# A change to a kernel

A Trainium2 kernel in raw Bass. Each change is traced through the code before it is run; then its result is given, and at the end why.

## The inputs

From the reference program:

~~~python
kernel_name = 'mk_adaln_ffn_d1_seqx_r2_412dc3'
~~~

The reference program's inputs, by name, type and shape:

~~~text
x: float32 [32, 128, 512]
itok_B_0_63: int32 [32]
L0_cond_W: float32 [64, 512, 512]
L0_cond_b: float32 [64, 512]
L0_ffn_w_gate: float32 [1536, 512]
L0_ffn_w_up: float32 [1536, 512]
L0_ffn_w_down: float32 [512, 1536]
~~~

## The kernel

This version passes the check below. Parts that the changes do not touch are left out, as marked.

~~~python
from contextlib import ExitStack
import concourse.bass as bass
from concourse import mybir
B, S, H = 32, 128, 512
CATS = 64
INNER = 1536
BLOCK = 32
P = 128
CHUNK = 512
CHUNKS = B * S // CHUNK
BPC = CHUNK // S
KH = H // P
NT = INNER // P
ROW = NT * CHUNK
PIECE_TILES = 3
PIECE = PIECE_TILES * CHUNK
Q = NT // PIECE_TILES
PIECES = Q * CHUNKS
WCOLS = INNER * H // P
WBLOCKS = WCOLS // BLOCK
TILE_BLOCKS = 512 // BLOCK
SLICES = 3
WSLICES = WCOLS // 512
BANKS = 6
PASS1 = (6, 5, 6, 5, 6, 6, 0, 0)
LEAD = 8
RING = 4
SPILLED = 19
KEPT = PIECES - SPILLED
AHEAD = 6
PASS2 = {5: (0, 0, 3, 4), 6: (4, 4, 4, 4), 7: (4, 4, 1, 0)}
# ... lines 32 to 39 stand in the diff
TINY = 1e-12
ROUND = 1.5 * 2.0 ** 23
ROUND32 = ROUND * 32
RMAX = bass.bass_isa.ReduceOp.max
def adaln_ffn(nc, x, cats, cond_w, cond_b, w_gate, w_up, w_down, out):
# ... lines 45 to 47 left out
    gate_dram = nc.dram_tensor("gate_scratch", (PIECES, P, PIECE), f32, kind="Internal").ap()
    up_dram = nc.dram_tensor("up_scratch", (PIECES, P, PIECE), f32, kind="Internal").ap()
    prod_dram = nc.dram_tensor("product_scratch", (SPILLED, P, PIECE), f32, kind="Internal").ap()
    ctx = ExitStack()
    with ctx:
        arena = ctx.enter_context(nc.sbuf_tensor("arena", [P, 207 * 1024], mybir.dt.uint8))
        base = nc.sbuf_base - 207 * 1024
        def place(name, offset, shape, dt):
            return nc.alloc_sbuf_tensor_at(name, [P] + shape, dt, offset=base + offset)
        K = 1024
        wt_gate = place("wt_gate", 0, [2, KH, INNER], f16)
        prod_ring = place("prod_ring", 0, [RING, PIECE], f32)
        prod_kept = place("prod_kept", 24 * K, [KEPT - 2 * RING, PIECE], f32)
        cond_head = place("cond_head", 24 * K, [CHUNKS - 1, KH, CHUNK], f32)
        xq_head = place("xq_head", 24 * K, [CHUNKS - 1, KH, 2, CHUNK], f16)
        bias_rows = place("bias_rows", 80 * K, [H], f32)
        onehot = place("onehot", 82 * K, [B], f32)
        xcode = place("xcode", 84 * K, [KH * CHUNK], i16)
        wd_tile = place("wd_tile", 88 * K, [INNER], f32)
        ramp = place("ramp", 94 * K, [32], f32)
        ramp_turned = place("ramp_turned", 94 * K + 128, [32], f32)
        code = place("code", 80 * K, [2, PIECE], i16)
        sigq = place("sigq", 86 * K, [PIECE], u16)
        cmag = place("cmag", 89 * K, [2, PIECE], i16)
        act_codes = place("act_codes", 0, [PIECES, PIECE], i16)
        wt_up = place("wt_up", 96 * K, [2, KH, INNER], f16)
        wt_down = place("wt_down", 120 * K, [2, NT, H], f16)
        w_ring = place("w_ring", 96 * K, [BPC, KH, H], f32)
        x_ring = place("x_ring", 128 * K, [BPC, H], f32)
        xt = place("xt", 136 * K, [2, KH, S], f32)
        R = 144 * K
        wf = place("wf", R, [WSLICES, 512], f32)
        wparts = place("wparts", R + 24 * K, [WSLICES, 2, 512], f16)
        stage = place("stage", R + 36 * K, [2, PIECE_TILES, CHUNK], f32)
        gate_ring = place("gate_ring", R, [RING, PIECE], f32)
        sig = place("sig", R + 24 * K, [2, PIECE], f32)
        back_ring = place("back_ring", R, [AHEAD, PIECE], f32)
# ... lines 85 to 91 stand in the diff
        o_odd_head = place("o_odd_head", R + 44 * K, [Q // 2, 2, PIECE_TILES, CHUNK], f16)
        o_odd_tail = place("o_odd_tail", 0, [Q // 2, 2, PIECE_TILES, CHUNK], f16)
        gate_odd = place("gate_odd", R, [PIECE], f32)
        ocode = place("ocode", R + 6 * K, [2, PIECE], i16)
        sgn = place("sgn", R + 12 * K, [2, PIECE], i16)
        gate_even = place("gate_even", R + 30 * K, [PIECE], f32)
        x_res = place("x_res", R + 36 * K, [2, H], f32)
        y_out = place("y_out", R + 40 * K, [2, H], f32)
        C = R + 56 * K
        wstep = place("wstep", C, [3, WBLOCKS], f32)
        wrecip = place("wrecip", C + 2304, [3, WBLOCKS], f32)
        ident32 = place("ident32", C + 4608, [P], f32)
        ident16 = place("ident16", C + 5120, [P], f16)
# ... lines 105 to 115 left out
        assert C + 7136 <= 207 * K
        def cond_chunk_at(i):
            last = isinstance(i, int) and i == CHUNKS - 1
            return cond_last[:, 0:1, :, :] if last else cond_head[:, bass.ds(i, 1), :, :]
        def xq_at(i, part):
            last = isinstance(i, int) and i == CHUNKS - 1
            return xq_last[:, 0:1, :, part, :] if last else xq_head[:, bass.ds(i, 1), :, part, :]
        def act_piece(n):
            return act_codes[:, bass.ds(n, 1), :].rearrange("p a n -> p (a n)")
# ... lines 125 to 130 left out
        def back_slot(k):
            return (k + RING) % AHEAD
        def up_place(p):
            slot = UP_SLOTS[p]
            return up_ring[:, slot, :] if slot < AHEAD else up_extra[:, slot - AHEAD, :]
        def up_before(p):
            return max((i for i in range(p) if UP_SLOTS[i] == UP_SLOTS[p]), default=None)
# ... lines 138 to 146 stand in the diff
            if h == 0:
                return o_even[:, q, :, :, :]
            return o_odd_head[:, q, :, :, :] if q < Q // 2 else o_odd_tail[:, q - Q // 2, :, :, :]
        def stored(n, side):
            return 16 * (PIECES // 2 * side + Q // 2 * (n // Q) + n % Q // 2 + 1)
# ... lines 152 to 155 left out
        def due(count, at, of):
            return -(-(at + 1) * count // of) + -at * count // of
        names = iter(range(NS))
        def scalar_column():
            n = next(names)
            return scal[:, n:n + 1]
# ... lines 162 to 167 stand in the diff
            if r < 2:
                return psum[BPC + r][:, :]
            if r == 2:
                return wt_bank[:, :, :, :].rearrange("p h k n -> p (h k n)").bitcast(f32)
            return bias_bank[:, :]
        TURN_BANKS = (wt_bank, bias_bank, psum[5], psum[4], psum[3], psum[2])
        def turn_bank(n):
            bank = TURN_BANKS[n if n < len(TURN_BANKS) else n % 2]
            if bank is wt_bank:
                return wt_bank[:, :, :, :]
            return bank[:, :].bitcast(f16).rearrange("p (h k n) -> p h k n", h=2, k=KH)
        def sem(name):
            return ctx.enter_context(nc.semaphore(name))
# ... lines 181 to 191 left out
        wt_ready = [sem(f"wt_ready{n}") for n in range(SLICES)]
        wscale_ready = sem("wscale_ready")
# ... lines 194 to 198 left out
        tile_done, tile_copied, piece_maxed = sem("tile_done"), sem("tile_copied"), sem("piece_maxed")
        part_maxed = sem("part_maxed")
        stage_out = [sem(f"stage_out{n}") for n in range(2)]
        gate_in = [sem(f"gate_in{n}") for n in range(RING)]
        code_made, sig_made, sigq_made = sem("code_made"), sem("sig_made"), sem("sigq_made")
        neg_made, mag_vector, mag_scalar = sem("neg_made"), sem("mag_vector"), sem("mag_scalar")
        product_made = sem("product_made")
# ... lines 206 to 212 stand in the diff
        sgn_made, signed_made = sem("sgn_made"), sem("signed_made")
        ucode_made, prod_used = sem("ucode_made"), sem("prod_used")
        ocode_made, ohigh_made, o_ready = sem("ocode_made"), sem("ohigh_made"), sem("o_ready")
        xres_in = [sem(f"xres_in{n}") for n in range(2)]
# ... lines 217 to 229 left out
        s_g, k_g, s_u, k_u = (scalar_column() for _ in range(4))
# ... lines 231 to 235 left out
        wg_view = w_gate.rearrange("(n p) h -> p n h", p=P)
        wu_view = w_up.rearrange("(n p) h -> p n h", p=P)
        wd_view = w_down.rearrange("(m p) i -> p m i", p=P)
        wf_down = wf[:, :, :].rearrange("p (m j) c -> p m (j c)", m=KH)
        def piece_rows(dram, n):
            return dram[bass.ds(n, 1), :, :].rearrange("a p n -> (a p) n")
        def held(eng, value):
            if not isinstance(value, int):
# ... lines 244 to 247 left out
        def _(sp):
            def load_x_batch(i, r, first):
                b = BPC * i + r
                if not first:
                    turned = held(sp, b - BPC + 1)
                    sp.wait_ge(idx_in, 16)
                    sp.wait_ge(x_turned, turned)
                sp.dma_start(x_ring[:, r, :],
                             x_flat[bass.ds(b, 1), :, :].rearrange("a s d -> (a s) d")).then_inc(x_in[r], 16)
            def load_w_batch(i, r, first):
                b = BPC * i + r
                cat = sp.value_load(cat_id[0:1, bass.ds(b, 1)], min_val=0, max_val=CATS - 1)
                sp.wait_ge(idx_in, 16)
# ... lines 261 to 286 stand in the diff
                sp.wait_ge(idx_in, 16)
                sp.wait_ge(wdown_maxed, m + 1)
                sp.dma_start(wd_tile[:, :], wd_view[:, bass.ds(m, 1), :].rearrange("p a i -> p (a i)"))\
# ... lines 290 to 293 left out
            def load_gate(j):
                n = gate_piece(j)
                sp.wait_ge(stage_out[n % Q % 2], stored(n, 0))
                sp.dma_start(gate_ring[:, j % RING, :], piece_rows(gate_dram, n)).then_inc(gate_in[j % RING], 16)
            def store_product(j):
                sp.wait_ge(product_made, j + 1)
                sp.dma_start(piece_rows(prod_dram, j), prod_ring[:, j % RING, :]).then_inc(product_out[j % RING], 16)
# ... lines 301 to 308 left out
            for k in range(SPILLED):
                sp.wait_ge(product_out[k % RING], 16 * (k // RING) + 16)
                if k < AHEAD - RING:
                    sp.wait_ge(sigq_made, PIECES - AHEAD + RING + k + 1)
                else:
# ... lines 314 to 329 stand in the diff
                sp.dma_start(gate_again(q), piece_rows(gate_dram, n)).then_inc(gate_again_in[q % 2], 16)
            def load_again(n, q):
                sp.dma_start(up_again(q), piece_rows(up_dram, n)).then_inc(up_again_in[q % 2], 16)
                load_gate_again(n, q)
# ... lines 334 to 347 stand in the diff
                sp.wait_ge(umag_made, PIECES - 1 if n == 0 else PIECES)
                sp.wait_ge(ucode_made, n + 1)
                sp.wait_ge(sgn_made, n + 1)
                load_again(n + 2, n)
            for n in range(Q + 1, 2 * Q + 1):
# ... lines 353 to 355 left out
            def finish_chunk(i, pairs_left, last):
                for r in range(BPC):
                    if r < pairs_left:
                        used = held(sp, Q * i + 2 * Q + r + 2)
# ... lines 360 to 362 left out
                        load_again(Q * i + 2 * Q + r + 3, r + 1)
# ... lines 364 to 366 left out
                    sp.dma_start(out[bass.ds(BPC * i + r, 1), :, :].rearrange("a s h -> (a s) h"),
                                 y_out[:, r % 2, :]).then_inc(y_out_done[r % 2], 16)
                    if not last or r < 2:
# ... lines 370 to 378 left out
        def _(pool):
            def over_partitions(which):
                pool.wait_ge(part_max, which + 1)
                nc.gpsimd.partition_all_reduce(am[which], pm[which], P, RMAX).then_inc(all_max, 1)
# ... lines 383 to 385 left out
        def _(act):
# ... lines 387 to 389 left out
            def copy_xt(i, r, first):
# ... lines 391 to 394 left out
                nc.scalar.activation(xt[:, r % 2, :, :], psum[4 + r % 2][:, :].rearrange("p (k s) -> p k s", k=KH),
                                     ACT.Copy).then_inc(x_copied, 1)
            def high_part(w, n, slot, used):
# ... lines 398 to 400 left out
                nc.scalar.activation(wparts[:, bass.ds(slot, 1), 0, :].rearrange("p a c -> p (a c)"),
                                     wf[:, bass.ds(n, 1), :].rearrange("p a c -> p (a c)"),
                                     ACT.Copy, scale=w_mul[w]).then_inc(w_high, 1)
            def copy_wt(n):
                act.wait_ge(w_turned, n + 1)
                nc.scalar.activation(wt_gate[:, :, :, n * P:(n + 1) * P], turn_bank(n), ACT.Copy).then_inc(w_copied, 1)
            def turn_wt(w, it, j):
                n = WSLICES * w + SLICES * it + j
                act.wait_ge(w_low, n + 1)
                for h in range(2):
                    if w == 1:
                        dst = wt_up[:, h, :, bass.ds((SLICES * it + j) * P, P)]
                    else:
                        dst = wt_down[:, h, 4 * j:4 * j + 4, bass.ds(it * P, P)]
                    act.dma_start(dst, wparts[:, j, h, :], transpose=True).then_inc(wt_ready[j], 16)
# ... lines 416 to 427 stand in the diff
            for r in range(BPC):
                copy_xt(CHUNKS - 1, r, False)
                if r == 0:
# ... lines 431 to 434 left out
            for k in range(1, KH):
                nc.scalar.activation(xcode[:, k * CHUNK:(k + 1) * CHUNK], cond_head[:, 0, k, :], ACT.Copy, scale=k_x)\
# ... lines 437 to 439 left out
            def copy_tile(i, n, first, dram, side):
                q, t = n // PIECE_TILES, NT * i + n
                done = 16 * (Q // 2) * i + 16 * (q // 2)
                if n % PIECE_TILES == 0 and (not first or q >= 2):
                    act.wait_ge(stage_out[q % 2], done)
                    act.wait_ge(piece_maxed, Q * i + q - 1)
# ... lines 446 to 454 stand in the diff
            def gate_chunk(i, first, w, late):
                it = i if w == 1 else i - 4
                used = 32 * (KH * (w - 1) + it)
                for n in range(NT):
# ... lines 459 to 461 left out
                    if late:
                        if n == 7:
                            act.wait_ge(wscale_ready, w + 1)
                        if 7 <= n < 7 + SLICES:
                            high_part(w, n - 7, n - 7, used)
                        if n >= NT - SLICES:
                            turn_wt(w, it, n - NT + SLICES)
                    else:
                        if n % 4 == 1:
                            high_part(w, SLICES * it + n // 4, n // 4, used)
# ... lines 472 to 479 left out
            def gate_code(j):
# ... lines 481 to 485 left out
                nc.scalar.activation(code[:, j % 2, :], gate_ring[:, j % RING, :], ACT.Copy, scale=k_g)\
                    .then_inc(code_made, 1)
            def sigmoid(j):
# ... lines 489 to 491 left out
                nc.scalar.activation(sig[:, j % 2, :], code[:, j % 2, :], ACT.Sigmoid, scale=s_g)\
                    .then_inc(sig_made, 1)
            def code_magnitude(j):
# ... lines 495 to 497 left out
                nc.scalar.activation(cmag[:, j % 2, :], code[:, j % 2, :], ACT.Abs).then_inc(mag_scalar, 1)
            j = 0
            for c in range(CHUNKS):
                for n in range(NT):
                    copy_tile(CHUNKS + c, n, False, up_dram, 1)
                    if j < PIECES and due(PASS1[c], n, NT):
                        if j == 0:
                            for w_slot in range(SLICES):
# ... lines 506 to 508 left out
                            gate_code(j + 1)
                        sigmoid(j)
                        if mag_by_act(j):
                            code_magnitude(j)
# ... lines 513 to 530 stand in the diff
                    act.wait_ge(gate_again_in[q % 2], 32 * i + (16 if q < 2 else 32))
                    if not first or q >= 2:
                        act.wait_ge(signed_made, Q * i + q - 1)
                    nc.scalar.activation(sgn[:, q % 2, :], gate_again(q), ACT.Sign).then_inc(sgn_made, 1)
                    if not first or q >= 2:
                        act.wait_ge(up_again_in[q % 2], 32 * i + (0 if q < 2 else 16))
                    if not first or q >= 2:
                        act.wait_ge(o_ready, Q * i + q - 1)
                    nc.scalar.activation(ocode[:, q % 2, :], up_again(q), ACT.Copy, scale=k_u)\
                        .then_inc(ucode_made, 1)
            act.wait_ge(scale_ready, R_UP)
            for k in range(PIECES - 2):
                up_magnitude(k)
            act.wait_ge(umag_made, PIECES - 2)
            first_up_codes()
            for k in range(PIECES - 2, PIECES):
                up_magnitude(k)
            act.wait_ge(umag_made, PIECES)
# ... lines 549 to 552 left out
        def _(pe):
            pe.wait_ge(ident_made, 1)
            def turn_x(i, r, first):
                b = BPC * i + r
# ... lines 557 to 565 stand in the diff
                pe.wait_ge(x_copied, b + 1)
                pe.wait_ge(w_in[r], 16 * i + 16)
                if not first:
                    pe.wait_ge(cond_copied, b - BPC + 1)
                if last:
                    pe.wait_ge(cond_copied, B - BPC + 1)
                for m in range(KH):
                    bank = psum[0] if last and m < KH // 2 else psum[r]
                    for k in range(KH):
                        mm = nc.tensor.matmul(bank[:, m * S:(m + 1) * S], w_ring[:, r, k, m * P:(m + 1) * P],
                                              xt[:, r % 2, k, :], start=(k == 0), stop=(k == KH - 1))
                    if last and m == KH // 2 - 1:
                        mm.then_inc(last_half_done, 1)
                mm.then_inc(cond_done, 1)
            def turn_w(n):
# ... lines 581 to 583 left out
                elif TURN_BANKS[n] is psum[3]:
                    pe.wait_ge(cond_copied, B)
                elif TURN_BANKS[n] is psum[2]:
                    pe.wait_ge(cond_copied, B - 1)
                elif TURN_BANKS[n] is psum[4] or TURN_BANKS[n] is psum[5]:
                    pe.wait_ge(x_copied, B)
                for h in range(2):
                    for k in range(KH):
                        mm = nc.tensor.transpose(turn_bank(n)[:, h, k, :], wparts[:, n, h, k * P:(k + 1) * P], ident16[:, :])
                mm.then_inc(w_turned, 1)
            def cond_chunk(i, first, last):
                for r in range(BPC):
                    if r < BPC - 1:
                        turn_x(i, r + 1, first)
                    elif not last:
                        turn_x(i + 1, 0, False)
                    cond_matmul(i, r, first, last and r == BPC - 1)
            turn_x(0, 0, True)
            pe.wait_ge(onehot_made, 1)
            for m in range(KH):
                mm = nc.tensor.matmul(bias_bank[:, m * B:(m + 1) * B], bias_rows[0:CATS, m * P:(m + 1) * P],
                                      onehot[0:CATS, :], start=True, stop=True)
            mm.then_inc(bias_summed, 1)
            cond_chunk(0, True, False)
            with pe.Fori(1, CHUNKS - 1) as i:
                cond_chunk(i, False, False)
# ... lines 610 to 626 stand in the diff
                if not first:
                    pe.wait_ge(xq_ready, KH + i)
                for n in range(NT):
                    if first:
# ... lines 631 to 641 left out
            for j in range(SLICES):
                pe.wait_ge(wt_ready[j], 32 * KH)
            with pe.Fori(0, CHUNKS - 1) as i:
                for n in range(NT):
                    tile_matmul(CHUNKS + i, i, n, wt_up, False)
            for n in range(NT):
                tile_matmul(2 * CHUNKS - 1, CHUNKS - 1, n, wt_up, False)
            def down_tile(h, q, r, t):
                k, bank = PIECE_TILES * q + t, down_bank(h, r)
                o_hi, o_lo = (o_slot(h, q)[:, part, t, r * P:(r + 1) * P] for part in range(2))
                nc.tensor.matmul(bank, o_hi, wt_down[:, 0, k, :], start=(k == 0), stop=False)
                nc.tensor.matmul(bank, o_hi, wt_down[:, 1, k, :], start=False, stop=False)
                return nc.tensor.matmul(bank, o_lo, wt_down[:, 0, k, :], start=False, stop=(k == NT - 1))
            def first_piece():
                for t in range(PIECE_TILES):
                    if t < PIECE_TILES - 1:
# ... lines 658 to 660 left out
                    for r in range(BPC):
                        mm = down_tile(0, 0, r, t)
                mm.then_inc(piece_used, 1)
            def down_quarter(i, h, q, first):
                pe.wait_ge(o_ready, Q * i + q + 1)
                for r in range(BPC):
                    if q == 0 and not first:
                        pe.wait_ge(y_made, BPC * (i - 2) + r + 1)
                    for t in range(PIECE_TILES):
                        mm = down_tile(h, q, r, t)
                    if q == Q - 1:
                        mm.then_inc(out_done, 1)
                if q < Q - 1:
                    mm.then_inc(piece_used, 1)
            for j in range(SLICES):
                pe.wait_ge(wt_ready[j], 64 * KH)
            pe.wait_ge(tile_copied, 2 * NT * CHUNKS)
            pe.wait_ge(max_used, PIECES - 1)
            for n in range(WARM):
                nc.tensor.matmul(down_bank(1, 1), wt_down[:, 0, n, 0:P], wt_down[:, 0, n, :], start=True, stop=True)
            for h in range(2):
                for q in range(Q):
# ... lines 683 to 686 left out
            with pe.Fori(1, CHUNKS // 2) as pair:
                for h in range(2):
                    for q in range(Q):
                        down_quarter(2 * pair + h, h, q, False)
        @block.vector
        def _(dve):
            steps = [0]
            def link(ins):
                steps[0] += 1
                ins.then_inc(scalar_step, 1)
# ... lines 697 to 699 left out
            link(V.memset(ident32[:, :], 0.0))
# ... lines 701 to 703 left out
            for g in range(P // 32):
                mine = slice(32 * g, 32 * g + 32)
                done = V.tensor_scalar(ident32[mine, mine], ramp[mine, :], ramp_turned[mine, 0:1], None, ALU.is_equal)
                if g < P // 32 - 1:
# ... lines 708 to 713 left out
            V.tensor_copy(ident16[:, :], ident32[:, :]).then_inc(ident_made, 1)
# ... lines 715 to 722 left out
            def weight_scale(w, which):
# ... lines 724 to 733 left out
                V.tensor_copy(tmp[0], am[which]).then_inc(wscale_ready, 1)
            def blocks(a, w, n):
                return a[:, w, bass.ds(n * TILE_BLOCKS, TILE_BLOCKS)].unsqueeze(2).to_broadcast([P, TILE_BLOCKS, BLOCK])
            def quantise_slice(w, n):
                count = WSLICES * w + n + 1
                flat = wf[:, bass.ds(n, 1), :].rearrange("p a c -> p (a c)")
                by_block = wf[:, bass.ds(n, 1), :].rearrange("p a (g e) -> p (a g) e", e=BLOCK)
# ... lines 741 to 745 left out
            def low_part(w, n, slot):
                dve.wait_ge(w_high, WSLICES * w + n + 1)
                dve.wait_ge(w_stepped, WSLICES * w + n + 1)
                high, low = (wparts[:, bass.ds(slot, 1), h, :].rearrange("p a c -> p (a c)") for h in range(2))
                V.scalar_tensor_tensor(out=low, in0=wf[:, bass.ds(n, 1), :].rearrange("p a c -> p (a c)"),
                                       scalar=w_mul[w], in1=high, op0=ALU.mult, op1=ALU.subtract).then_inc(w_low, 1)
            def add_bias(i, r):
                b = BPC * i + r
                dve.wait_ge(cond_done, b + 1)
                V.tensor_tensor(cond_chunk_at(i)[:, :, :, r * S:(r + 1) * S].rearrange("p a k s -> p (a k) s"),
                                psum[r][:, :].rearrange("p (k s) -> p k s", k=KH),
                                bias[:, bass.ds(b, 1), :].rearrange("p a k -> p (a k)").unsqueeze(2).to_broadcast([P, KH, S]),
                                ALU.add).then_inc(cond_copied, 1)
            def cond_chunk(i, weights=None, between=None):
                for r in range(BPC):
                    if weights is not None:
                        n = BPC * (i - 4) + r
                        quantise_slice(0, n)
                        if r >= weights:
                            low_part(0, n - 2, n - 2)
                    add_bias(i, r)
                    if between:
                        between(r)
                dve.wait_ge(cond_copied, BPC * i + BPC)
                V.tensor_reduce(cond_max[:, bass.ds(i, 1)],
                                cond_chunk_at(i).rearrange("p a k s -> p (a k s)"),
                                AX.X, ALU.max, apply_absolute_value=True)
            dve.wait_ge(bias_summed, 1)
            link(V.tensor_copy(bias[:, :, :], bias_bank[:, 0:KH * B].rearrange("p (k b) -> p b k", k=KH)))
            cond_chunk(0)
            def gate_blocks(m):
                dve.wait_ge(wgate_in, 16 * m + 16)
                part = WBLOCKS // KH
# ... lines 779 to 795 stand in the diff
            def last_max(at, cols, ks=slice(0, KH)):
                link(V.tensor_reduce(cond_max[:, at:at + 1], cond_last[:, 0, ks, cols], AX.XY, ALU.max,
                                     apply_absolute_value=True))
            old = (BPC - 1) * S
# ... lines 800 to 805 left out
            for half in range(2):
# ... lines 807 to 811 left out
                V.tensor_tensor(cond_last[:, 0, ks, old:CHUNK],
                                psum[half * (BPC - 1)][:, ks.start * S:ks.stop * S].rearrange("p (k s) -> p k s", s=S),
                                bias[:, B - 1, ks].unsqueeze(2).to_broadcast([P, KH // 2, S]),
# ... lines 815 to 819 left out
                last_max(CHUNKS + half, slice(old, CHUNK), ks)
# ... lines 821 to 825 left out
            def split_codes(i, k=None):
                ks = slice(0, KH) if k is None else slice(k, k + 1)
                code = xcode[:, ks.start * CHUNK:ks.stop * CHUNK].rearrange("p (k s) -> p k s", s=CHUNK)
                count = KH + i if k is None else k + 1
# ... lines 830 to 839 left out
            def piece_max(i, q, side):
                dve.wait_ge(tile_copied, NT * (CHUNKS * side + i) + PIECE_TILES * (q + 1))
                V.tensor_reduce(tile_max[:, side, bass.ds(Q * i + q, 1)], stage[:, q % 2, :, :].rearrange("p t c -> p (t c)"),
                                AX.X, ALU.max, apply_absolute_value=True).then_inc(piece_maxed, 1)
            def last_piece_max(side):
# ... lines 845 to 851 stand in the diff
                    V.tensor_reduce(tile_max[:, side, PIECES - 1 + n:PIECES + n], part,
                                    AX.X, ALU.max, apply_absolute_value=True)\
                        .then_inc(piece_maxed if n else part_maxed, 1)
            def down_blocks(i):
                dve.wait_ge(wdown_tile_in, 16 * i + 16)
                V.tensor_reduce(wstep[:, 2, bass.ds(i * (WBLOCKS // KH), WBLOCKS // KH)],
                                wd_tile[:, :].rearrange("p (g e) -> p g e", e=BLOCK),
                                AX.X, ALU.max, apply_absolute_value=True).then_inc(wdown_maxed, 1)
            def gate_chunk(i, w):
                it = i if w == 1 else i - 4
                last = isinstance(i, int) and i == CHUNKS - 1
                if not last:
                    x_codes(i + 1)
                for q in range(Q):
                    if q < SLICES:
                        quantise_slice(w, SLICES * it + q)
                        low_part(w, SLICES * it + q, q)
                    if last and q == Q - 1:
# ... lines 870 to 891 left out
            V.tensor_scalar(xcode[:, 0:CHUNK], cond_head[:, 0, 0, :], k_x, None, ALU.mult).then_inc(xcode_made, 1)
# ... lines 893 to 938 left out
            def max_step(j):
# ... lines 940 to 950 left out
                if SPILLED + RING <= j < PIECES - RING:
                    at = j - SPILLED - RING
                    dve.wait_ge(tile_done, NT * (CHUNKS + -(-(6 * at + 6) // 8)))
                V.tensor_tensor_reduce(product_at(j), cmag[:, j % 2, :], sigq[:, :], 1.0, 0.0, ALU.mult, ALU.max,
                                       p_max[:, j:j + 1]).then_inc(product_made, 1)
            def act_step(m):
                n = gate_piece((SPILLED + m) % PIECES)
                used = -(-(3 * (n + 1) - 24) // 8)
                if used > 0 and 3 * n < 80:
                    dve.wait_ge(tile_done, NT * (CHUNKS + min(used, CHUNKS - 1)))
                if m >= RING:
                    dve.wait_ge(act_made, m - 2)
                if m < KEPT:
                    src = product_at(SPILLED + m)
                else:
                    k = m - KEPT
                    dve.wait_ge(back_in[back_slot(k)], 16 * (k // AHEAD) + 16)
                    src = back_ring[:, back_slot(k), :]
                V.tensor_scalar(act_piece(n), src, k_p, None, ALU.mult).then_inc(act_made, 1)
            j = m = 0
            waiting = 0
            for c in range(CHUNKS):
                for n in range(NT):
                    q = n // PIECE_TILES
                    if n % PIECE_TILES == PIECE_TILES - 1:
# ... lines 976 to 978 left out
                        if c == CHUNKS - 1 and q == Q - 1:
# ... lines 980 to 992 left out
                    if j < PIECES and due(PASS1[c], n, NT):
# ... lines 994 to 997 left out
            step_from_max(UP, tile_max[:, 1, :], tmp[2], s_u, k_u)
            dve.wait_ge(act_made, PIECES)
            def product_max(k):
                dve.wait_ge(umag_made, k + 1)
                if k >= 2:
                    dve.wait_ge(max_used, k - 1)
                V.tensor_tensor_reduce(junk[:, k % 2, :], act_piece(max_piece(k)), umag[:, k % MSLOTS, :], 1.0, 0.0,
                                       ALU.mult, ALU.max, o_max[:, k:k + 1]).then_inc(max_used, 1)
# ... lines 1006 to 1008 left out
            dve.wait_ge(max_used, PIECES)
            def signed_up(i, q):
                dve.wait_ge(ucode_made, Q * i + q + 1)
                dve.wait_ge(sgn_made, Q * i + q + 1)
                V.tensor_tensor(ocode[:, q % 2, :], ocode[:, q % 2, :], sgn[:, q % 2, :], ALU.mult).then_inc(signed_made, 1)
            def signed_third(t):
                cols = slice(t * CHUNK, (t + 1) * CHUNK)
# ... lines 1016 to 1018 left out
                V.tensor_tensor(ocode[:, 0, cols], ocode[:, 0, cols], sgn[:, 0, cols], ALU.mult)\
                    .then_inc(signed_made if t == PIECE_TILES - 1 else third_signed, 1)
            step_from_max(PROD, o_max[:, :], c_o, s_o, k_o, lambda: signed_third(0))
            dve.wait_ge(scale_ready, R_PROD)
            def first_codes():
                for t in range(PIECE_TILES):
                    cols, last = slice(t * CHUNK, (t + 1) * CHUNK), t == PIECE_TILES - 1
                    high, low = (o_slot(0, 0)[:, part, t, :] for part in range(2))
                    if t:
                        signed_third(t)
                    dve.wait_ge(signed_made if last else third_signed, 1 if last else t + 1)
                    V.scalar_tensor_tensor(out=ocode[:, 0, cols], in0=act_codes[:, 0, cols], scalar=k_o,
                                           in1=ocode[:, 0, cols], op0=ALU.mult, op1=ALU.mult)\
                        .then_inc(prod_used if last else third_coded, 1)
                    dve.wait_ge(prod_used if last else third_coded, 1 if last else t + 1)
                    V.tensor_scalar(high, ocode[:, 0, cols], ROUND32, ROUND32, ALU.add, ALU.subtract)\
                        .then_inc(ohigh_made if last else third_high, 1)
                    dve.wait_ge(ohigh_made if last else third_high, 1 if last else t + 1)
                    V.tensor_tensor(low, ocode[:, 0, cols], high, ALU.subtract)\
                        .then_inc(o_ready if last else third_ready, 1)
                signed_up(0, 1)
                V.tensor_scalar(k_y, s_o, w_div[2], None, ALU.mult).then_inc(ky_made, 1)
# ... lines 1041 to 1047 stand in the diff
                                       op0=ALU.mult, op1=ALU.mult).then_inc(prod_used, 1)
                dve.wait_ge(prod_used, n + 1)
                if not first and q < Q - 1:
                    dve.wait_ge(piece_used, (Q - 1) * (i - 2) + q + 1)
                elif not first:
                    dve.wait_ge(out_done, BPC * (i - 1))
                V.tensor_scalar(high, ocode[:, q % 2, :], ROUND32, ROUND32, ALU.add, ALU.subtract)\
# ... lines 1055 to 1060 stand in the diff
                if not first or r >= 2:
                    dve.wait_ge(y_out_done[r % 2], 32 * i + (0 if r < 2 else 16))
                V.scalar_tensor_tensor(out=y_out[:, r % 2, :], in0=down_bank(h, r), scalar=k_y, in1=x_res[:, r % 2, :],
                                       op0=ALU.mult, op1=ALU.add).then_inc(y_made, 1)
            for h in range(2):
                for q in range(Q):
# ... lines 1067 to 1072 stand in the diff
                for h in range(2):
                    i = 2 * pair + h
                    for q in range(Q):
                        product_codes(i, q, h, False, last and h == 1)
# ... lines 1077 to 1085 left out
_OUTS = [((B, S, H), 'float32')]
# ... lines 1087 to 1104 left out
~~~

## The check

Each version is built for the chip and then run in the instruction-level simulator with its race detector on. The run must end, and the outputs must be finite and agree with the reference within bounds. A version can fail by a data race, a semaphore race, a deadlock, NaN or inf, wrong values, a read of memory that it has not written, or a refusal by the build. The simulator fills memory that was never written with NaN and refuses most reads of bytes that still belong to an earlier tile.

## Change 1, to the kernel above

~~~diff
--- before.py
+++ after.py
@@ -32,8 +32,10 @@
 MSLOTS = 4
 ACT_MAG = 3
 TURNED = 7
-UP_SLOTS = (5, 0, 1, 2, 3, 4, 8, 6, 7, 5, 0, 1, 2, 3, 4, 8, 6, 7, 5, 0, 1, 2, 3, 4, 8, 6, 7, 1, 3, 4)
-EVEN_AT, ODD_AT = 18, 19
+LOCAL = 4
+LOADED = PIECES - LOCAL
+UP_SLOTS = (5, 0, 1, 2, 3, 4, 6, 5, 0, 1, 2, 3, 4, 6, 5, 0, 1, 2, 3, 4, 6, 5, 0, 1, 2, 6, 3, 4)
+EVEN_AT, ODD_AT = 21, 22
 WARM = 11
 ACT_QMAX = 32767.0
 W_QMAX = 7.0
@@ -85,7 +87,7 @@
         cond_last = place("cond_last", R + 48 * K, [1, KH, CHUNK], f32)
         xq_last = place("xq_last", R + 48 * K, [1, KH, 2, CHUNK], f16)
         up_ring = place("up_ring", R, [AHEAD, PIECE], f32)
-        up_extra = place("up_extra", R + 36 * K, [3, PIECE], f32)
+        up_extra = place("up_extra", R + 48 * K, [1, PIECE], f32)
         umag = place("umag", 96 * K, [MSLOTS, PIECE], i16)
         junk = place("junk", 108 * K, [2, PIECE], bf16)
         o_even = place("o_even", 96 * K, [Q, 2, PIECE_TILES, CHUNK], f16)
@@ -138,9 +140,13 @@
         def up_count(p):
             return 16 * UP_SLOTS[:p + 1].count(UP_SLOTS[p])
         def max_piece(k):
-            return (k - 2) % PIECES if k < 2 else k if k < PIECES - 2 else k - PIECES + 2
+            if k < 2:
+                return PIECES - 2 + k
+            if k < LOCAL:
+                return PIECES - LOCAL + k - 2
+            return k - 2 if k < PIECES - 2 else k - PIECES + 2
         def up_again(q):
-            return up_place(PIECES - 4 + q % 2)
+            return up_place(LOADED - 2 + q % 2)
         def gate_again(q):
             return (gate_odd if q % 2 else gate_even)[:, :]
         def o_slot(h, q):
@@ -162,6 +168,10 @@
         psum = [ctx.enter_context(nc.psum_tensor(f"bank{n}", [P, CHUNK], f32)) for n in range(6)]
         wt_bank = ctx.enter_context(nc.psum_tensor("wt_bank", [P, 2, KH, P], f16))
         bias_bank = ctx.enter_context(nc.psum_tensor("bias_bank", [P, 512], f32))
+        def up_bank(i, n):
+            if isinstance(i, int) and i == 2 * CHUNKS - 1 and n >= BANKS:
+                return bias_bank[:, :] if n % 2 else wt_bank[:, :, :, :].rearrange("p h k n -> p (h k n)").bitcast(f32)
+            return psum[n % BANKS][:, :]
         def down_bank(h, r):
             if h == 0:
                 return psum[r][:, :]
@@ -206,7 +216,7 @@
         product_out = [sem(f"product_out{n}") for n in range(RING)]
         back_in = [sem(f"back_in{n}") for n in range(AHEAD)]
         act_made = sem("act_made")
-        up_in = [sem(f"up_in{n}") for n in range(AHEAD + 3)]
+        up_in = [sem(f"up_in{n}") for n in range(AHEAD + 1)]
         umag_made, max_used = sem("umag_made"), sem("max_used")
         up_again_in = [sem(f"up_again_in{n}") for n in range(2)]
         gate_again_in = [sem(f"gate_again_in{n}") for n in range(2)]
@@ -261,26 +271,27 @@
                 if not first:
                     sp.wait_ge(cond_done, b - BPC + 1)
                 sp.dma_start(w_ring[:, r, :, :],
-                             cond_w[bass.ds(cat, 1), :, :].rearrange("a (k p) h -> p (a k) h", p=P))\
+                             cond_w[bass.ds(cat, 1), :, :].rearrange("a (p k) h -> p (a k) h", k=KH))\
                     .then_inc(w_in[r], 16)
             sp.dma_start(cat_id[0:1, :], cats.rearrange("(a n) -> a n", a=1)).then_inc(idx_in, 16)
-            load_x_batch(0, 0, True)
+            for r in range(2):
+                load_x_batch(0, r, True)
             sp.wait_ge(idx_in, 16)
             for r in range(BPC):
                 load_w_batch(0, r, True)
-                if r < BPC - 1:
-                    load_x_batch(0, r + 1, True)
-            def load_chunk(i, gate_part):
+                if r < BPC - 2:
+                    load_x_batch(0, r + 2, True)
+            def load_chunk(i, gate_parts):
                 for r in range(BPC):
                     load_x_batch(i, r, False)
                     load_w_batch(i, r, False)
-                    if gate_part is not None and r % 2 == 1:
-                        at = SLICES * (gate_part + r // 2)
+                    if r in gate_parts:
+                        at = SLICES * gate_parts[r]
                         sp.dma_start(wf[:, at:at + SLICES, :], wg_view[:, at:at + SLICES, :]).then_inc(wgate_in, 16)
-            load_chunk(1, 0)
-            load_chunk(2, 2)
+            load_chunk(1, {3: 0})
+            load_chunk(2, {0: 1, 1: 2, 3: 3})
             with sp.Fori(3, CHUNKS) as i:
-                load_chunk(i, None)
+                load_chunk(i, {})
             sp.wait_ge(w_low, WSLICES)
             sp.dma_start(wf[:, :, :], wu_view).then_inc(wup_in, 16)
             with sp.Fori(0, KH) as m:
@@ -314,16 +325,13 @@
                     sp.wait_ge(act_made, KEPT + k - AHEAD + 1)
                 sp.dma_start(back_ring[:, back_slot(k), :], piece_rows(prod_dram, k)).then_inc(back_in[back_slot(k)], 16)
             def load_up(p):
-                n, before = max_piece(p + 2), up_before(p)
+                n, before = max_piece(p + LOCAL), up_before(p)
                 if p < AHEAD:
                     sp.wait_ge(act_made, PIECES - AHEAD + p + 1)
                 elif before is not None:
-                    sp.wait_ge(umag_made, before + 3)
-                elif UP_SLOTS[p] == AHEAD + 2:
+                    sp.wait_ge(umag_made, before + LOCAL + 1)
+                else:
                     sp.wait_ge(tile_done, 2 * NT * CHUNKS)
-                else:
-                    sp.wait_ge(umag_made, UP_SLOTS[p] - AHEAD + 1)
-                    sp.wait_ge(stage_out[UP_SLOTS[p] - AHEAD], 16 * PIECES)
                 sp.wait_ge(stage_out[n % Q % 2], stored(n, 1))
                 sp.dma_start(up_place(p), piece_rows(up_dram, n)).then_inc(up_in[UP_SLOTS[p]], 16)
             def load_gate_again(n, q):
@@ -334,14 +342,20 @@
             def load_x(b, r):
                 sp.dma_start(x_res[:, r % 2, :], x_flat[bass.ds(b, 1), :, :].rearrange("a s d -> (a s) d"))\
                     .then_inc(xres_in[r % 2], 16)
-            for p in range(PIECES - 2):
+            for p in range(LOADED - 3):
                 load_up(p)
-                if p == PIECES - 6:
-                    sp.wait_ge(umag_made, EVEN_AT + 3)
-                    load_gate_again(0, 0)
-            sp.wait_ge(umag_made, ODD_AT + 3)
-            load_gate_again(1, 1)
-            sp.wait_ge(umag_made, PIECES - 2)
+            for p in (LOADED - 2, LOADED - 1, LOADED - 3):
+                load_up(p)
+            for q, at in ((0, EVEN_AT), (1, ODD_AT)):
+                sp.wait_ge(umag_made, at + LOCAL + 1)
+                load_gate_again(q, q)
+            sp.wait_ge(tile_copied, 2 * NT * CHUNKS)
+            for q in range(2):
+                sp.dma_start(piece_rows(up_dram, PIECES - 2 + q), stage[:, q, :, :].rearrange("p t c -> p (t c)"))\
+                    .then_inc(stage_out[q], 16)
+            for q in range(2):
+                sp.wait_ge(stage_out[q], 16 * PIECES)
+            sp.wait_ge(umag_made, 2)
             for q in range(2):
                 load_x(q, q)
             for n in range(Q + 1):
@@ -416,12 +430,13 @@
             def cond_chunk(i, first, weights=None):
                 for r in range(BPC):
                     copy_xt(i, r, first)
+                    if weights == 1 and r == 1:
+                        act.wait_ge(wscale_ready, 1)
                     if weights is not None and r >= weights:
                         high_part(0, BPC * (i - 4) + r - 1, BPC * (i - 4) + r - 1, 0)
             cond_chunk(0, True)
             with act.Fori(1, 4) as i:
                 cond_chunk(i, False)
-            act.wait_ge(wscale_ready, 1)
             cond_chunk(4, False, 1)
             with act.Fori(5, CHUNKS - 1) as i:
                 cond_chunk(i, False, 0)
@@ -446,9 +461,9 @@
                 act.wait_ge(tile_done, t + 1)
                 if t == 2 * NT * CHUNKS - 1:
                     act.wait_ge(piece_maxed, 2 * PIECES)
-                nc.scalar.activation(stage[:, q % 2, n % PIECE_TILES, :], psum[n % BANKS][:, :], ACT.Copy)\
+                nc.scalar.activation(stage[:, q % 2, n % PIECE_TILES, :], up_bank(i, n), ACT.Copy)\
                     .then_inc(tile_copied, 1)
-                if n % PIECE_TILES == PIECE_TILES - 1:
+                if n % PIECE_TILES == PIECE_TILES - 1 and t < 2 * NT * CHUNKS - 2 * PIECE_TILES:
                     act.wait_ge(tile_copied, t + 1)
                     act.dma_start(piece_rows(dram, Q * i + q - side * PIECES),
                                   stage[:, q % 2, :, :].rearrange("p t c -> p (t c)")).then_inc(stage_out[q % 2], 16)
@@ -513,18 +528,24 @@
                         j += 1
             assert j == PIECES
             def up_magnitude(k):
+                if k >= MSLOTS:
+                    act.wait_ge(max_used, k - MSLOTS + 1)
+                if 2 <= k < LOCAL:
+                    for t in range(PIECE_TILES):
+                        ins = nc.scalar.activation(umag[:, k % MSLOTS, t * CHUNK:(t + 1) * CHUNK],
+                                                   psum[PIECE_TILES * (k - 2) + t][:, :], ACT.Abs, scale=k_u)
+                    ins.then_inc(umag_made, 1)
+                    return
                 if k < 2:
                     src = stage[:, k, :, :].rearrange("p t c -> p (t c)")
                 else:
-                    act.wait_ge(up_in[UP_SLOTS[k - 2]], up_count(k - 2))
-                    src = up_place(k - 2)
-                if k >= MSLOTS:
-                    act.wait_ge(max_used, k - MSLOTS + 1)
+                    act.wait_ge(up_in[UP_SLOTS[k - LOCAL]], up_count(k - LOCAL))
+                    src = up_place(k - LOCAL)
                 nc.scalar.activation(umag[:, k % MSLOTS, :], src, ACT.Abs, scale=k_u).then_inc(umag_made, 1)
             def first_up_codes():
                 act.wait_ge(gate_again_in[0], 16)
                 nc.scalar.activation(sgn[:, 0, :], gate_again(0), ACT.Sign).then_inc(sgn_made, 1)
-                act.wait_ge(up_in[UP_SLOTS[PIECES - 4]], up_count(PIECES - 4))
+                act.wait_ge(up_in[UP_SLOTS[LOADED - 2]], up_count(LOADED - 2))
                 nc.scalar.activation(ocode[:, 0, :], up_again(0), ACT.Copy, scale=k_u).then_inc(ucode_made, 1)
             def up_codes(i, first):
                 for q in range(1 if first else 0, Q):
@@ -557,9 +578,9 @@
                 pe.wait_ge(x_in[r], 16 * i + 16)
                 if not first or r >= 2:
                     pe.wait_ge(x_copied, b - 1)
+                by_part = x_ring[:, r, :].rearrange("s (p k) -> s k p", k=KH)
                 for k in range(KH):
-                    mm = nc.tensor.transpose(psum[4 + r % 2][:, k * S:(k + 1) * S],
-                                             x_ring[:, r, k * P:(k + 1) * P], ident32[:, :])
+                    mm = nc.tensor.transpose(psum[4 + r % 2][:, k * S:(k + 1) * S], by_part[:, k, :], ident32[:, :])
                 mm.then_inc(x_turned, 1)
             def cond_matmul(i, r, first, last=False):
                 b = BPC * i + r
@@ -610,17 +631,20 @@
             cond_chunk(CHUNKS - 1, False, True)
             def tile_matmul(i, c, n, wt, first):
                 t = NT * i + n
-                if not first or n >= BANKS:
+                bank = up_bank(i, n)
+                if isinstance(i, int) and i == 2 * CHUNKS - 1 and n >= BANKS:
+                    if n >= BANKS + 2:
+                        pe.wait_ge(tile_copied, t - 1)
+                elif not first or n >= BANKS:
                     pe.wait_ge(tile_copied, t - BANKS + 1)
-                bank = psum[n % BANKS]
                 for k in range(KH):
                     if first and n == 0:
                         pe.wait_ge(xq_ready, k + 1)
                     w_hi, w_lo = (wt[:, h, k, n * P:(n + 1) * P] for h in range(2))
                     x_hi, x_lo = (xq_at(c, h)[:, :, k, :].rearrange("p a s -> p (a s)") for h in range(2))
-                    nc.tensor.matmul(bank[:, :], w_hi, x_hi, start=(k == 0), stop=False)
-                    nc.tensor.matmul(bank[:, :], w_hi, x_lo, start=False, stop=False)
-                    mm = nc.tensor.matmul(bank[:, :], w_lo, x_hi, start=False, stop=(k == KH - 1))
+                    nc.tensor.matmul(bank, w_hi, x_hi, start=(k == 0), stop=False)
+                    nc.tensor.matmul(bank, w_hi, x_lo, start=False, stop=False)
+                    mm = nc.tensor.matmul(bank, w_lo, x_hi, start=False, stop=(k == KH - 1))
                 mm.then_inc(tile_done, 1)
             def gate_chunk(i):
                 first = isinstance(i, int) and i == 0
@@ -779,17 +803,17 @@
                 V.tensor_reduce(wstep[:, 0, m * part:(m + 1) * part],
                                 wf[:, SLICES * m:SLICES * (m + 1), :].rearrange("p n (g e) -> p (n g) e", e=BLOCK),
                                 AX.X, ALU.max, apply_absolute_value=True).then_inc(wblocks_maxed, 1)
-            def after_chunk_3(r):
-                if r == 0:
-                    gate_blocks(3)
-                if r == 1:
+            def in_chunk_3(r):
+                if r < 3:
+                    gate_blocks(r + 1)
+                if r == 2:
                     dve.wait_ge(wblocks_maxed, KH)
                     weight_steps(0, WG)
                 if r == 3:
                     weight_scale(0, WG)
-            cond_chunk(1, None, lambda r: gate_blocks(0) if r == 3 else None)
-            cond_chunk(2, None, lambda r: gate_blocks(r // 2 + 1) if r % 2 == 1 else None)
-            cond_chunk(3, None, after_chunk_3)
+            cond_chunk(1)
+            cond_chunk(2, None, lambda r: gate_blocks(0) if r == 3 else None)
+            cond_chunk(3, None, in_chunk_3)
             cond_chunk(4, 2)
             with dve.Fori(5, CHUNKS - 1) as i:
                 cond_chunk(i, 0)
@@ -845,7 +869,7 @@
                 for n, (a, b) in enumerate(((0, PIECE_TILES - 1), (PIECE_TILES - 1, PIECE_TILES))):
                     if n and side:
                         dve.wait_ge(tile_done, 2 * NT * CHUNKS)
-                        part = psum[(NT - 1) % BANKS][:, :]
+                        part = up_bank(2 * CHUNKS - 1, NT - 1)
                     else:
                         dve.wait_ge(tile_copied, NT * CHUNKS * (side + 1) - PIECE_TILES + b)
                         part = stage[:, 1, a:b, :].rearrange("p t c -> p (t c)")
@@ -1041,7 +1065,8 @@
             def product_codes(i, q, h, first, last=False):
                 n = Q * i + q
                 high, low = (o_slot(h, q)[:, part, :, :].rearrange("p t c -> p (t c)") for part in range(2))
-                if not (last and q == Q - 1):
+                early = isinstance(i, int) and i == 0 and q < Q - 1
+                if not early and not (last and q == Q - 1):
                     signed_up(i + (q + 1) // Q, (q + 1) % Q)
                 dve.wait_ge(signed_made, n + 1)
                 V.scalar_tensor_tensor(out=ocode[:, q % 2, :], in0=act_piece(n), scalar=k_o, in1=ocode[:, q % 2, :],
@@ -1055,6 +1080,8 @@
                     .then_inc(ohigh_made, 1)
                 dve.wait_ge(ohigh_made, n + 1)
                 V.tensor_tensor(low, ocode[:, q % 2, :], high, ALU.subtract).then_inc(o_ready, 1)
+                if early:
+                    signed_up(i, q + 1)
             def finish_tile(i, r, h, first):
                 dve.wait_ge(out_done, BPC * i + r + 1)
                 dve.wait_ge(xres_in[r % 2], 32 * i + (16 if r < 2 else 32))
@@ -1067,6 +1094,8 @@
                     if h == 0 and q == 0:
                         first_codes()
                     else:
+                        if h and q == 0:
+                            dve.wait_ge(stage_out[1], 16 * PIECES)
                         product_codes(h, q, h, True)
             dve.wait_ge(ky_made, 1)
             def down_pair(pair, first, last):
~~~

### Trace

1. Hunks in order.
 - Constants: `LOCAL = 4`, `LOADED = 28`, a 28-entry `UP_SLOTS`, `EVEN_AT, ODD_AT = 21, 22`.
 - `up_extra` shrinks to one slot at R+48K.
 - `max_piece` and `up_again` are remapped.
 - `up_bank` is new: tiles 6 to 11 of the last up chunk use `wt_bank`/`bias_bank`.
 - `up_in` has 7 semaphores.
 - SP start: order of x loads, row order of `cond_w`, timing of the gate weight parts.
 - SP reload: `load_up` waits, order of loads, SP storing up pieces 30 and 31, x loads behind `stage_out`.
 - ACT: the `wscale_ready` wait moves; `copy_tile` bank and store condition; `up_magnitude` reads PSUM for k = 2, 3.
 - PE: strided transposes; `tile_matmul` bank and waits.
 - DVE: `gate_blocks` moved to chunks 2 and 3; `last_piece_max` bank; `signed_up` later for chunk 0; a `stage_out[1]` wait.

2. Index maps. PIECES = 32. `max_piece` gives k=0,1 -> 30,31; k=2,3 -> 28,29; k=4..29 -> 2..27; k=30,31 -> 0,1. Each piece appears once. `load_up(p)` takes `max_piece(p + 4)`: p=0..25 -> 2..27, p=26,27 -> 0,1. `UP_SLOTS` has 7+7+7+7 = 28 entries, and slots 26 and 27 are 3 and 4, which is what `up_again(0)` and `up_again(1)` name. The maps agree.

3. Can a reload overwrite an unread slot? p is read by k = p+4, so `umag_made >= before + 5` is exact. p=7 (slot 5, before 0) waits 5. p=24 (slot 2, before 17) waits 22. The tail order is 26, 27, 25: slot 3 before 18 waits 23, slot 4 before 19 waits 24, slot 6 before 20 waits 25. Slot 6 first appears at p=6 and takes the `else`, `tile_done >= 192`, so `xq_last` at R+48K has no reader left. Per-slot counts remain in order: slot 6 is loaded at 6, 13, 20, 25.

4. Gate reload: `gate_even` at R+30K is slot 5, last p=21, k=25; the wait is 21+5 = 26. `gate_odd` at R is slot 0, last p=22, k=26; the wait is 27. `ocode` and `sgn` cover slots 1 and 2, last k=27 and 28; `first_up_codes` runs after `umag_made` reaches 30. All clear.

5. Does this order block? ACT k=29 needs p=25, which needs `umag_made` 25, made by k=24. Gate piece 0 needs 26. `first_up_codes` needs that gate load and p=26, both issued before SP reaches the store block. That block needs `tile_copied` 192 and `umag_made` 2, long met. Then n=0 waits 31, from k=30. No cycle.

6. Stores of pieces 30 and 31. The ACT condition `t < 186` drops the stores at t=188 and t=191; SP makes them after `tile_copied >= 192`. Per parity there are 16 gate and 16 up stores, giving 512 = `16 * PIECES`. ACT's last slot waits, q=2 and 3 of chunk 15, ask 480+16 = 496: stores of 28 and 29, still on ACT. SP increments come only after tile 191 is copied, hence after those waits, so they cannot meet them. Loads ask at most 16*(16+12+1+1) = 480. Readers of 30 and 31 come later on SP, behind `sp.wait_ge(stage_out[q], 16 * PIECES)`.

7. Could t be a loop value, making `t < ...` a problem at build? The ACT gate loop lines are left out. A false truth value would drop gate stores. The existing `t == ...` already puts `t` in a Python `if`, but that does not establish `<`. The printed lines cannot settle it, so it remains a residual risk and not a finding.

8. Overlays of `stage` (R+36K to R+48K). `x_res` (R+36K, 4K) is loaded after both `stage_out` at 512 and `umag_made >= 2`, so the stores and k=0,1 reads are over. `y_out` (R+40K) is written after `xres_in`, issued after the same waits. `o_odd_head` slot 0 covers R+44K to R+50K, touching stage slot 1 and `up_extra`; DVE has `dve.wait_ge(stage_out[1], 16 * PIECES)` before `product_codes(1, 0)`, and `max_used` 32 covers k=29's slot 6 read.

9. PSUM banks. In chunk 15 tiles n=0..5 fill banks 0..5, with `tile_copied >= t - 5` protecting the old tiles. n=6,8,10 take `wt_bank`, n=7,9,11 `bias_bank`. For n=8 the wait `tile_copied >= t - 1` covers tile t-2. For n=6,7 there is no new wait; the banks' last users are weight turns copied to `wt_gate`, which gate tiles consume much earlier. The exact wait is in a left-out stretch, but the up tiles follow at least seven chunks whose weights depend on those copies.

10. k=2 reads banks 0..2 = piece 28, k=3 banks 3..5 = piece 29. ACT itself passed `tile_done` for them. Next PE writer is the warm-up, in `psum[5]`, after `max_used >= 31`. `umag` slots 2 and 3 are first uses; they overlay `wt_up`, whose last reader is tile 191, which ACT awaited. Only the third activation increments `umag_made`. The Trainium skill calls ScalarE strict FIFO and attaches increments to completion of the engine instruction, so the third's completion follows the first two. PSUM reads on ScalarE with SBUF i16 output are legal.

11. `last_piece_max` reads `up_bank(15, 11)` = `bias_bank` after `tile_done` 192; ACT copies the same bank only after `piece_maxed` 64. The two engines do not meet in that bank. PE has finished writing.

12. Condition product. `(p k)` puts row 4p+k of `cond_w` in partition p, block k; `by_part[:, k, :]` takes x columns 4p+k. The contraction pairs match, all 512 once. Output columns m stay as before. The transpose operand has dim 0 as partitions and step 4 along the row, an element step within one row.

13. Gate weights: chunk 1 r=3 issues part 0, chunk 2 r=0,1,3 issue 1,2,3. DVE waits 16 in chunk 2, then 32, 48, 64 in chunk 3. The Trainium skill warns that DMAs in flight sharing a semaphore can fill one another's count. Was this already possible? Formerly part 1 went out at b=7 on `cond_done >= 4`, before DVE's wait for part 0 at `cond_done` 8; the hazard has the same form there. Here the DVE waits lie a batch or more after issue: part 3 needs `cond_done` 8, while the wait for 32 follows 13. It counts as a small risk. `wblocks_maxed >= KH` at r=2 follows all four maxima. ACT's `wscale_ready` wait at r=1 precedes the first `high_part` (r >= 1), and `weight_scale` is in chunk 3, so it neither reads early nor blocks.

14. `signed_up`. `first_codes` makes (0,1); product (0,1) ends with (0,2); (0,2) ends with (0,3); (0,3) begins with (1,0); (1,0) begins with (1,1). Each wait `signed_made >= n + 1` has its maker earlier. ACT's code for q=2 needs `o_ready` 1 and `signed_made` 1, already made. Early x loads have no unmet need: x slots 0 and 1 are fresh.

15. Weighing: no certain fault appears. The riskiest new access is ACT reading `psum[0..5]` for pieces 28 and 29, closed by `up_bank` diverting tiles 6 to 11 and by PE's `max_used >= 31` wait. What remains open is `t < ...` on a loop value and the shared `wgate_in`. The forecast is a pass.

Verdict before the run: it passes the check (chance of passing: 82 in 100).

### Result

The version failed with a data race.

~~~text
RaceCondition: Single-core race (core 0)
READ(stage_71) without proper synchronization with prior op WRITE(stage_71) which is Activation instruction #462, but this READ is only synchronized with Activation instructions through #461.
Prior Instruction I-2247 : ACT Activation wait:S[piece_maxed]>=64 out=[dt.float32@stage_71_set+2560:[[3072, 128], [1, 512]]] in=[dt.float32@bias_bank_set:[[512, 128], [1, 512]], 0, 1, 0] func=ActivationFunctionType.Copy  update:S[tile_copied]++1
Current Instruction I-2250 : ACT Activation out=[dt.int16@umag_79_set+1536:[[6144, 128], [1, 1536]]] in=[dt.float32@stage_71_set+1536:[[3072, 128], [1, 1536]], 0, dt.float32@scal_102_set+27:[[48, 128], [1, 1]], 0] func=ActivationFunctionType.Abs  update:S[umag_made]++1
~~~

## Trying a fix

`I-2250` is `up_magnitude(1)`: it reads `stage` at +1536, which is slot 1, into `umag` +1536. `I-2247` is the copy of tile 191 from `bias_bank` to +2560, the last third of that slot. ACT is known complete only through #461, and that copy is #462. Its own wait, `piece_maxed` 64, stands before it and covers copies up to 191 in number, since `last_piece_max` takes the last tile from PSUM. Formerly `act.wait_ge(tile_copied, t + 1)` ahead of the last store also ordered the read. The change put `t < 2 * NT * CHUNKS - 2 * PIECE_TILES` on the `if` that guards both, so the wait vanished with the store. ACT needs `tile_copied` 192 before it reads `stage`. One wait before the magnitude loop supplies it for k=0 and k=1, and leaves the stores on SP.

~~~diff
--- before.py
+++ after.py
@@ -561,4 +561,5 @@
                         .then_inc(ucode_made, 1)
             act.wait_ge(scale_ready, R_UP)
+            act.wait_ge(tile_copied, 2 * NT * CHUNKS)
             for k in range(PIECES - 2):
                 up_magnitude(k)
~~~

The new wait asks for exactly 192 copies, all issued earlier by ACT itself, so it orders `I-2247` before `I-2250` and cannot block. No later increment of `tile_copied` exists to race with it, and no space changes. The dropped wait for piece 30 is covered too. What remains is a second fault hidden so far, such as in the early x loads, the PSUM magnitudes or the `signed_up` order; recounting their waits shows none, so a pass is likely. Chance of passing: 85 in 100.

The patched version passed the check.

The run confirms that a wait for 192 copies before the magnitude loop removes the reported race, and no second fault appeared; the patched version was not run on a chip. The patch cures the fault. It also orders `up_magnitude(0)` after tile 191's copy, as the wait before the change did, although that read needs only the first 189 copies, which `piece_maxed` 64 already covers. A wait for k=1 alone would be narrower, and no run tested it. The stores stay on SP.

## Why change 1 failed

The rule behind the message is that a same-engine read of written SBUF needs a wait for the write's completion or an explicit drain; issue order alone does not serve. Before the change the wait ahead of the last store gave it. The Trainium skill (VectorE page) measured stale same-engine reads, but one intervening DVE op removed them. Here `up_magnitude(0)` intervenes on ScalarE, a case that measurement does not settle, so harm on a chip is unclear.

The trace in hindsight. Step 6 is the place. It quotes the condition `t < 186`, says it "drops the stores at t=188 and t=191", and follows only the `stage_out` counts. The wait was never listed, although the diff prints it directly under the changed `if`.

Step 8 says the `k=0,1` reads are over before the overlays, and never asks what orders those reads after the copies into `stage`. Step 11 sees that DVE takes the last tile from `bias_bank` after `tile_done`. It does not draw the consequence that DVE's maxima tell ACT nothing about the completion of the copy of tile 191.

Step 10 relies on strict FIFO for the three activations sharing one increment. That concerns which completion the count stands for and gives a later ACT read of `stage` no ordering. Step 15 therefore ranked the PSUM reads as the riskiest access, when the older `stage` read had lost its guard. The counts 496, 480 and 512 stand, and the patched version leaves them as they were.

To carry over. When a DMA store is moved or made conditional, list the completion waits that leave with it, and check each later access of the same buffer on the old engine against the exact count still guaranteed, here 191 instead of 192.
